# A change to a kernel

A Trainium2 kernel in raw Bass. Each change is traced through the code before it is run; then its result is given, and at the end why.

## The inputs

From the reference program:

~~~python
kernel_name = 'mk_adj_resnorm_d2_adj_r2_100cc3'
~~~

The reference program's inputs, by name, type and shape:

~~~text
x: float32 [8, 1024, 64]
adj: float32 [1024, 1024]
L0_gnn_weight: float32 [320, 64]
L0_gnn_bias: float32 [64]
L1_gnn_Wh: float32 [8, 64, 128]
L1_gnn_bh: float32 [8, 128]
L1_gnn_W_out: float32 [1024, 64]
L1_gnn_b_out: float32 [64]
~~~

## The kernel

This version passes the check below. Parts that the changes do not touch are left out, as marked.

~~~python
from contextlib import ExitStack
import concourse.bass as bass
from concourse import mybir
P = 128
ALU = mybir.AluOpType
ACT = mybir.ActivationFunctionType
F32 = mybir.dt.float32
F32R = mybir.dt.float32r
I32 = mybir.dt.int32
AX_X = mybir.AxisListType.X
NEG_INF = -1e16
NEVER = 1e30
LOWEST = -3e38
SLOPE = 0.01
EPS = 1e-5
BANK = 512
class Job:
    def __init__(self, pair, odd, shift=0):
        n = odd + shift
        self.pair = pair + n // 2
        self.odd = n % 2
        self.at = (pair, odd)
    def back(self, n):
        return Job(self.at[0], self.at[1], -n)
    def count(self, each, plus=0):
        return self.pair * (2 * each) + (self.odd * each + plus)
def wait(eng, sem, value):
    if isinstance(value, int) and value <= 0:
        return
    eng.wait_ge(sem, value)
def program(nc, x, adj, w0, b0, wh, bh, wout, bout, out):
    B, N, C = x.shape
    H, _, D = wh.shape
    NT = N // P
    HT = NT // 2
    JOBS1 = B * H
    JOBS = JOBS1 + B
    assert 2 * C == P and D == P and N == 2 * BANK and H % 2 == 0 and B % 2 == 0
    with ExitStack() as ctx:
        def sb(name, shape, dt=F32, to=ctx):
            return to.enter_context(nc.sbuf_tensor(name, shape, dt))
        def sem(name):
            return ctx.enter_context(nc.semaphore(name))
        x1_dram = nc.dram_tensor("x1_scratch", [B, P, NT * C], F32, kind="Internal").ap()
# ... lines 45 to 57 left out
def prologue(nc, ctx, sem, env):
    x, adj, w0, b0, wh, bh, bout = (env[k] for k in ("x", "adj", "w0", "b0", "wh", "bh", "bout"))
    B, N, C, H, NT = (env[k] for k in ("B", "N", "C", "H", "NT"))
# ... lines 61 to 63 left out
    BC = B * C
    NP = B // 2
    assert B == NT and B == H
    with ExitStack() as tmp:
        def sb(name, shape, dt=F32):
            return tmp.enter_context(nc.sbuf_tensor(name, shape, dt))
        bank = tmp.enter_context(nc.psum_tensor("pro_psum", [P, 8, BANK], F32))
# ... lines 71 to 83 left out
        stat = sb("stat", [P, 2, 4, B])
# ... lines 85 to 119 left out
        s_x1 = sem("p_x1")
# ... lines 121 to 134 left out
        def adj_banks(t):
            return bank[:, 2 * (t % 2):2 * (t % 2) + 2, :].rearrange("p a (j n) -> p (a j) n", n=P)
        def x1_banks(t):
            return bank[:, 4 + 2 * (t % 2):6 + 2 * (t % 2), :].rearrange("p a (b n) -> p (a b) n", n=P)
        def u_banks(t):
            return bank[:, 4 * (t % 2):4 * (t % 2) + 4, 0:4 * C].rearrange("p b (k n) -> p b k n", k=2)
        m_bank = bank[:, 6, :].rearrange("p (h k c) -> p h k c", k=2, c=C)
        @block.sync
        def _(sp):
            for t in range(NT):
                sp.dma_start(graph[:, t, :], adj[t * P:(t + 1) * P, :]).then_inc(s_adj[t], 16)
            for t in range(NT):
                sp.wait_ge(s_x1, t + 1)
                sp.dma_start(x1_dram.rearrange("b p (t c) -> p t b c", c=C)[:, t], x1[:, t % 2, :, 0]
                             ).then_inc(s_st[t % 2], 16)
            sp.wait_ge(s_mlo, 1)
            sp.dma_start(m_now[:].bitcast(F32), m_table[:, 0].bitcast(F32).rearrange("p k c -> p (k c)")
                         ).then_inc(s_mfirst, 16)
            for k in range(2):
                sp.wait_ge(s_st[k], 16 * (NT // 2))
            sp.wait_ge(s_mfirst, 16)
        @block.scalar
        def _(act):
            for k in range(2):
                act.dma_start(wk[k * C:(k + 1) * C], w0.rearrange("(k c) o -> c k o", c=C)).then_inc(s_wk, 16)
            for b in range(B):
                act.dma_start(x0[:, :, b * C:(b + 1) * C],
                              x[b].rearrange("(t p) c -> p t c", p=P)).then_inc(s_x[b // 2], 16)
            act.dma_start(bias0[:], b0.rearrange("(a c) -> a c", a=1).broadcast_to([P, C])).then_inc(s_w, 16)
            act.dma_start(out_bias[:], bout.rearrange("(a c) -> a c", a=1).broadcast_to([P, C])).then_inc(s_w, 16)
            act.dma_start(w_rows, wh.rearrange("h c d -> c h d")).then_inc(s_w, 16)
            act.dma_start(bias_rows[:], bh).then_inc(s_w, 16)
# ... lines 167 to 188 left out
            def high_part(t):
                act.wait_ge(s_t1, t + 1)
                nc.scalar.activation(x_hi[:, :, t * P:(t + 1) * P], x1_banks(t), ACT.Copy).then_inc(s_hi, 1)
# ... lines 192 to 198 left out
        @block.gpsimd
        def _(pool):
            nc.gpsimd.memset(ident[:], 0.0)
            nc.gpsimd.memset(wbd[:], 0.0)
            nc.gpsimd.memset(sel[:], 0.0)
            nc.gpsimd.memset(half[:], -0.5).then_inc(s_blank, 1)
            pool.wait_ge(s_blank, 1)
            nc.gpsimd.affine_select(out=ident[:], in_=ident[:], compare_op=ALU.not_equal, fill=1.0, base=0,
                                    pattern=[[-1, P]], channel_multiplier=1).then_inc(s_id, 1)
            pool.wait_ge(s_w, 64)
            for t in range(NT):
                pool.wait_ge(s_ud, t + 1)
                nc.gpsimd.tensor_tensor(x0[:, t].rearrange("p (b c) -> p b c", b=B),
                                        x0[:, t].rearrange("p (b c) -> p b c", b=B),
                                        bias0[:].rearrange("p (a c) -> p a c", a=1).broadcast_to([P, B, C]),
                                        ALU.add).then_inc(s_own, 1)
            for t in range(NT):
                pool.wait_ge(s_sum, t + 1)
                nc.gpsimd.tensor_scalar(stat[:, t % 2, 1], stat[:, t % 2, 0], -1.0 / C, 0.0,
                                        ALU.mult, ALU.add).then_inc(s_lp, 1)
                pool.wait_ge(s_ssq, t + 1)
                nc.gpsimd.tensor_scalar(stat[:, t % 2, 3], stat[:, t % 2, 2], 1.0 / C, EPS,
                                        ALU.mult, ALU.add).then_inc(s_lp, 1)
                pool.wait_ge(s_lp, 3 * t + 2)
                nc.gpsimd.tensor_tensor(stat[:, t % 2, 3], stat[:, t % 2, 3], half[:], ALU.pow).then_inc(s_lp, 1)
        @block.vector
        def _(dve):
            dve.wait_ge(s_id, 1)
            nc.vector.tensor_tensor(dup[:], ident[:, 0:C], ident[:, C:P], ALU.add).then_inc(s_setup, 1)
            dve.wait_ge(s_setup, 1)
            for k in range(2):
# ... lines 230 to 235 left out
            for k, part in enumerate(diagonal):
                nc.vector.tensor_tensor(wbd[part, 2, k, :], wk[part, 1, :], wk[part, 3, :], ALU.add).then_inc(s_wbd, 1)
                nc.vector.tensor_tensor(wbd[part, 1, k, :], wk[part, 2, :], wk[part, 4, :], ALU.add).then_inc(s_wbd, 1)
            dve.wait_ge(s_wbd, 4)
            for k, part in enumerate(diagonal):
# ... lines 241 to 243 left out
            for k, part in enumerate(diagonal):
                nc.vector.tensor_tensor(wbd[part, 1, k, :], wbd[part, 1, k, :], wbd[part, 1, k, :],
                                        ALU.add).then_inc(s_wbd, 1)
            for t in range(NT):
                dve.wait_ge(s_ahi, t + 1)
# ... lines 249 to 257 left out
            for t in range(NT):
                nc.vector.tensor_reduce(lows[:, t:t + 1], graph[:, t, :], AX_X, ALU.min).then_inc(s_bad, 1)
                dve.wait_ge(s_vhi, t + 1)
                nc.vector.tensor_tensor(v_lo[:, t], bank[:, t % 2, :], v_hi[:, t].bitcast(F32),
                                        ALU.subtract).then_inc(s_vlo, 1)
            for t in range(NT):
                nc.vector.tensor_tensor(diag_tiles[:, t, :], graph[:, t, t * P:(t + 1) * P], ident[:],
                                        ALU.mult).then_inc(s_bad, 1)
            dve.wait_ge(s_bad, 2 * NT)
            nc.vector.reduce_sum(diag[:], diag_tiles, AX_X).then_inc(s_bad, 1)
            nc.vector.tensor_reduce(bad[:, 0:1], lows[:], AX_X, ALU.min).then_inc(s_bad, 1)
            dve.wait_ge(s_bad, 2 * NT + 2)
            nc.vector.tensor_reduce(bad[:, 1:2], diag[:], AX_X, ALU.min).then_inc(s_bad, 1)
            nc.vector.tensor_scalar(bad[:, 2:3], bad[:, 0:1], 0.0, None, ALU.is_lt).then_inc(s_bad, 1)
            dve.wait_ge(s_bad, 2 * NT + 4)
            nc.vector.scalar_tensor_tensor(out=bad[:, 3:4], in0=bad[:, 1:2], scalar=0.0, in1=bad[:, 2:3],
                                           op0=ALU.is_le, op1=ALU.max).then_inc(s_bad, 1)
            def residual(t):
                dve.wait_ge(s_av, NT + t + 1)
                if t == 0:
                    dve.wait_ge(s_own, NT)
                nc.vector.tensor_tensor(resid[:, t % 2].rearrange("p b c -> p (b c)"), bank[:, t % 2, :], x0[:, t],
                                        ALU.add).then_inc(s_r, 1)
                dve.wait_ge(s_r, t + 1)
                nc.vector.reduce_sum(stat[:, t % 2, 0], resid[:, t % 2], AX_X).then_inc(s_sum, 1)
            def low_part(t):
                dve.wait_ge(s_hi, t + 1)
                nc.vector.tensor_tensor(x_lo[:, :, t * P:(t + 1) * P], x1_banks(t),
                                        x_hi[:, :, t * P:(t + 1) * P].bitcast(F32), ALU.subtract).then_inc(s_lo, 1)
            residual(0)
            for t in range(NT):
                k = t % 2
                dve.wait_ge(s_lp, 3 * t + 1)
                if t >= 1:
                    dve.wait_ge(s_x1, t)
                nc.vector.tensor_tensor(cen[:, k], resid[:, k],
                                        stat[:, k, 1].rearrange("p (b c) -> p b c", c=1).broadcast_to([P, B, C]),
                                        ALU.add).then_inc(s_cen, 1)
                if t >= 2:
                    low_part(t - 2)
                if t == 0:
# ... lines 299 to 301 left out
                    dve.wait_ge(s_badt, 1)
                    nc.vector.tensor_reduce(badrow[:], bank[0:1, 2, 0:P], AX_X, ALU.max).then_inc(s_bad, 1)
                    dve.wait_ge(s_bad, 2 * NT + 6)
                    nc.vector.tensor_copy(general[0:1, :], badrow[:]).then_inc(s_bad, 1)
                dve.wait_ge(s_sq, t + 1)
                nc.vector.reduce_sum(stat[:, k, 2], sq[:, k], AX_X).then_inc(s_ssq, 1)
                if t + 1 < NT:
                    residual(t + 1)
# ... lines 310 to 315 left out
                nc.vector.tensor_tensor(x1[:, k], cen[:, k].rearrange("p b (k c) -> p b k c", k=1).broadcast_to([P, B, 2, C]),
                                        stat[:, k, 3].rearrange("p (b k c) -> p b k c", c=1, k=1).broadcast_to([P, B, 2, C]),
                                        ALU.mult).then_inc(s_x1, 1)
            low_part(NT - 1)
        @block.tensor
        def _(pe):
# ... lines 322 to 371 left out
            def turn_x1(t):
                pe.wait_ge(s_x1, t + 1)
                if t >= 2:
                    pe.wait_ge(s_lo, t - 1)
                for b in range(B):
                    last = nc.tensor.transpose(x1_banks(t)[:, b, :], x1[:, t % 2, b].rearrange("p k c -> p (k c)"),
                                               ident[:])
                last.then_inc(s_t1, 1)
# ... lines 380 to 395 left out
def attention(nc, ctx, sem, env):
    wh, wout, out = (env[k] for k in ("wh", "wout", "out"))
    B, N, C, H, D, NT, HT, JOBS1, JOBS = (env[k] for k in ("B", "N", "C", "H", "D", "NT", "HT", "JOBS1", "JOBS"))
# ... lines 399 to 401 left out
    def sb(name, shape, dt=F32):
        return ctx.enter_context(nc.sbuf_tensor(name, shape, dt))
    def ps(name, shape):
        return ctx.enter_context(nc.psum_tensor(name, shape, F32))
# ... lines 406 to 427 left out
    recip = sb("recip", [P, 2, NT])
    fin, fin2 = (head_neg[:, k].rearrange("p (t c) -> p t c", c=C) for k in range(2))
    x1_b, y_out = (head_act[:, k].rearrange("p (t c) -> p t c", c=C) for k in range(2))
    h_now = m_table[:].rearrange("p h k c -> p (h k c)").bitcast(F32)
    stat = sb("fstat", [P, 4, NT])
    idle = sb("idle", [P, NT])
    consts = sb("consts", [P, 5, NT])
    s_scores = sem("scores_ready")
    s_gated = sem("gated_ready")
    s_shift = sem("shift_ready")
    s_exp = sem("exp_ready")
    s_prob = sem("prob_ready")
    s_turned = sem("turned_ready")
    s_prob_t = sem("prob_t_ready")
    s_mixed = sem("mixed_ready")
    s_recip = sem("recip_ready")
    s_rst = sem("recip_stored")
    s_rbc = [sem(f"recip_spread{a}") for a in range(2)]
    s_norm = sem("mixed_n_ready")
    s_post = sem("post_product_ready")
    s_raw = sem("head_split_ready")
    s_act = sem("head_act_ready")
    s_out1 = sem("wout_product_ready")
    s_acc = sem("h_acc_ready")
    s_zero = sem("h_acc_zeroed")
    s_y = sem("y_product_ready")
    s_yraw = sem("y_raw_ready")
    s_yhi = sem("y_high_ready")
    s_ylow = sem("y_low_ready")
    s_ylo = [sem(f"y_low_moved{k}") for k in range(2)]
    s_h = sem("h_product_ready")
    s_hhi = sem("h_high_ready")
    s_hlo = sem("h_low_ready")
    s_hsp = sem("h_parts_spread")
    s_hrow = sem("h_rows_product_ready")
    s_hrc = sem("h_rows_ready")
    s_fin = sem("fin_ready")
    s_fd = sem("final_steps_dve")
    s_fs = sem("final_sums")
    s_fp = sem("final_steps_pool")
    s_m = sem("m_loaded")
    s_xr = [sem(f"x_rows_loaded{k}") for k in range(2)]
    s_wl = [sem(f"w_loaded{k}") for k in range(2)]
    s_x1 = sem("x1_b_loaded")
    s_store = sem("out_stored")
    s_consts = sem("consts_ready")
    s_gen = sem("general_dve")
    def kind(n):
        return 0 if n < 0 or n >= JOBS else 1 if n < JOBS1 else 2
    def run(eng, body):
        def one(n):
            body(Job(n // 2, n % 2), kind(n + 1), kind(n), kind(n - 1), kind(n - 2))
        for n in range(2):
            one(n)
        with eng.Fori(1, JOBS1 // 2 - 1) as pair:
            for odd in range(2):
                body(Job(pair, odd), 1, 1, 1, 1)
        for n in range(JOBS1 - 2, JOBS1 + 2):
            one(n)
        with eng.Fori(JOBS1 // 2 + 1, JOBS // 2 - 1) as pair:
            for odd in range(2):
                body(Job(pair, odd), 2, 2, 2, 2)
        for n in range(JOBS - 2, JOBS + 2):
            one(n)
    def pair_ahead(job):
        return job.odd == 0 and not (isinstance(job.pair, int) and job.pair >= JOBS1 // 2 - 1)
    def own_rows(job):
        return slice(job.odd * C, (job.odd + 1) * C)
    def batch(job, k):
        return job.pair // (H // 2) if k == 1 else (job.pair - JOBS1 // 2) * 2 + job.odd
    def head(job):
        return (job.pair % (H // 2)) * 2 + job.odd
    recip_dram = nc.dram_tensor("recip_scratch", [2, N], F32, kind="Internal").ap()
    block = ctx.enter_context(nc.Block())
    @block.sync
    def _(sp):
        def load_m(pair):
            sp.wait_ge(s_y, pair * 2)
            sp.dma_start(m_now[:].bitcast(F32),
                         m_table[:, pair % (H // 2)].bitcast(F32).rearrange("p k c -> p (k c)")).then_inc(s_m, 16)
        def move_low(job):
            sp.wait_ge(s_ylow, job.count(2, 2))
            other = slice((1 - job.odd) * C, (2 - job.odd) * C)
            sp.dma_start(y_parts[other, job.odd].bitcast(F32), y_raw[own_rows(job), :]).then_inc(s_ylo[job.odd], 16)
        def load_rows(job):
            wait(sp, s_mixed, job.count(2, -2))
            sp.dma_start(x_rows[:, job.odd], x1_dram[batch(job, 1)]).then_inc(s_xr[job.odd], 16)
        def load_weights(job):
            wait(sp, s_out1, job.count(1, -1))
            sp.dma_start(bias_now[:, job.odd], head_bias[:, head(job)]).then_inc(s_wl[job.odd], 16)
            for k in range(2):
                sp.dma_start(w_now[k * C:(k + 1) * C, job.odd], wh[head(job)]).then_inc(s_wl[job.odd], 16)
            sp.dma_start(wout_now[:, job.odd], wout.rearrange("(h d) c -> h d c", h=H)[head(job)]
                         ).then_inc(s_wl[job.odd], 16)
        def spread_recip(job, a):
            row = recip_dram[job.odd, a * BANK:(a + 1) * BANK]
            sp.wait_ge(s_recip, job.count(2, a + 1))
            with nc.allow_non_contiguous_dma(reason="512 numbers"):
                sp.dma_start(row.rearrange("(t p) -> p t", p=P), recip[:, job.odd, a * HT:(a + 1) * HT]
                             ).then_inc(s_rst, 16)
            sp.wait_ge(s_rst, job.count(32, 16 * a + 16))
            sp.dma_start(recip_b[:, a], row.rearrange("(k n) -> k n", k=1).broadcast_to([P, BANK])
                         ).then_inc(s_rbc[a], 16)
        def body(job, nxt, now, bef, bef2):
            if now == 1 and pair_ahead(job):
                load_m(job.pair + 1)
            if now == 1:
                load_rows(job)
            if bef:
                spread_recip(job.back(1), 1)
            if nxt == 1:
                move_low(job.back(-1))
            if now == 1:
                load_weights(job)
            if now:
                spread_recip(job, 0)
            if bef2 == 2:
                j2 = job.back(2)
                b = batch(j2, 2)
                sp.wait_ge(s_fd, j2.count(5, 5 - 5 * JOBS1))
                sp.dma_start(out[b].rearrange("(t p) c -> p t c", p=P), y_out).then_inc(s_store, 16)
            if bef == 2:
                j1 = job.back(1)
                if isinstance(j1.pair, int) and j1.pair == JOBS1 // 2 and j1.odd == 0:
                    sp.wait_ge(s_out1, JOBS1)
                wait(sp, s_fd, j1.count(5, 0 - 5 * JOBS1))
                sp.dma_start(x1_b.rearrange("p t c -> p (t c)"), x1_dram[batch(j1, 2)]).then_inc(s_x1, 16)
        move_low(Job(0, 0))
        run(sp, body)
        sp.wait_ge(s_store, 16 * B)
    @block.tensor
    def _(pe):
        def y_product(pair, a):
            cols = slice(a * BANK, (a + 1) * BANK)
            b = pair // (H // 2)
            nc.tensor.matmul(small[:], m_now[:], x_hi[:, b, cols], start=True, stop=False)
            nc.tensor.matmul(small[:], m_now[:], x_lo[:, b, cols], start=False, stop=True).then_inc(s_y, 1)
        def h_product(job, a):
            b = batch(job, 2)
            pe.wait_ge(s_acc, b * H + H)
            nc.tensor.matmul(small[:], sel[:, a], h_acc[:, b], start=True, stop=True).then_inc(s_h, 1)
        def post_product(job, k, a):
            pe.wait_ge(s_norm, job.count(2, a + 1))
            if k == 1:
                pe.wait_ge(s_wl[job.odd], job.pair * 64 + 64)
                nc.tensor.matmul(small[:], w_now[:, job.odd], mixed_n[:], start=True,
                                 stop=True).then_inc(s_post, 1)
            else:
                for i in range(HT):
                    last = nc.tensor.matmul(small[:, i * C:(i + 1) * C], mixed_n[:, i * P:(i + 1) * P],
                                            dup[:], start=True, stop=True)
                last.then_inc(s_post, 1)
        def post_free(job, k, a):
            if k == 1:
                wait(pe, s_raw, job.count(2, a + 1))
            elif k == 2:
                pe.wait_ge(s_fin, job.count(2, a + 1 - 2 * JOBS1))
        def body(job, nxt, now, bef, bef2):
            j1, j2, jn = job.back(1), job.back(2), job.back(-1)
            def mix(t):
                a, pair = t // HT, t % HT
                if pair == 0:
                    pe.wait_ge(s_prob_t, j1.count(NT, a * HT + HT))
                    wait(pe, s_norm, j1.count(2, a))
                if t == 0:
                    if bef == 1:
                        pe.wait_ge(s_xr[j1.odd], j1.pair * 16 + 16)
                    else:
                        pe.wait_ge(s_hrc, j1.count(1, 1 - JOBS1))
                for e in range(2):
                    m = 2 * pair + e
                    last = nc.tensor.matmul(mixed[e * C:(e + 1) * C, :], x_rows[:, j1.odd, m * C:(m + 1) * C],
                                            prob_t[:, a, m, :], start=(pair == 0), stop=(pair == HT - 1))
                if pair == HT - 1:
                    last.then_inc(s_mixed, 1)
            for t in range(NT):
                if bef and t % HT == HT - 1:
                    mix(t)
                if now:
                    wait(pe, s_gated, job.count(NT, t - 1))
                    if t == 0 and now == 1:
                        pe.wait_ge(s_yhi, job.count(1, 1))
# ... lines 610 to 622 left out
                if (t >= 3 and now) or (t < 3 and bef):
                    pe.wait_ge(s_prob, job.count(NT, t - 2))
                    wait(pe, s_prob_t, job.count(NT, t - 3))
                    for m in range(NT):
                        last = nc.tensor.transpose(turned[:, m, :], prob[:, (t - 3) % 4, m * P:(m + 1) * P], ident[:])
                    last.then_inc(s_turned, 1)
                if t == 1 and bef2:
                    post_free(j2, bef2, 0)
                    post_product(j2, bef2, 1)
                if t == 3 and bef2 == 1:
                    pe.wait_ge(s_act, j2.count(2, 2))
                    for a in range(2):
                        last = nc.tensor.matmul(small[a * C:(a + 1) * C, :], wout_now[:, j2.odd], head_act[:, a],
                                                start=True, stop=True)
                    last.then_inc(s_out1, 1)
                if t == 3 and now == 2:
                    if bef2 == 1:
                        pe.wait_ge(s_acc, j2.count(1, 1))
                    else:
                        post_free(j2, bef2, 1)
                    for i in range(HT):
                        last = nc.tensor.transpose(small[:, i * P:(i + 1) * P], h_now[:, i * P:(i + 1) * P], ident[:])
                    last.then_inc(s_hrow, 1)
                if t == (4 if nxt == 2 else 5) and bef2 == 1:
                    pe.wait_ge(s_acc, j2.count(1, 1))
                if t in (5, 6) and now == 1 and pair_ahead(job):
                    if t == 5:
                        pe.wait_ge(s_m, job.pair * 16 + 16)
                    else:
                        pe.wait_ge(s_yraw, job.pair * 2 + 3)
                    y_product(job.pair + 1, t - 5)
                if t in (4, 5) and nxt == 2:
                    if t == 4 and now == 2:
                        pe.wait_ge(s_hrc, job.count(1, 1 - JOBS1))
                    wait(pe, s_hhi, jn.count(2, t - 4 - 2 * JOBS1))
                    h_product(jn, t - 4)
                if t == 7 and bef:
                    if now == 1 and pair_ahead(job):
                        pe.wait_ge(s_yraw, job.pair * 2 + 4)
                    elif nxt == 2:
                        pe.wait_ge(s_hhi, jn.count(2, 2 - 2 * JOBS1))
                    elif nxt == 0:
                        post_free(j2, bef2, 1)
                        if now == 2:
                            pe.wait_ge(s_hrc, job.count(1, 1 - JOBS1))
                    post_product(j1, bef, 0)
                if bef and t % HT == 0:
                    mix(t)
# ... lines 671 to 675 left out
    def _(act):
        def y_copy(pair, a):
            act.wait_ge(s_y, pair * 2 + (a + 1))
            nc.scalar.activation(y_raw[:, a * BANK:(a + 1) * BANK], small[:], ACT.Copy).then_inc(s_yraw, 1)
        def y_high(job):
            rows = own_rows(job)
            act.wait_ge(s_yraw, job.pair * 2 + 2)
            nc.scalar.activation(y_parts[rows, job.odd], y_raw[rows, :], ACT.Copy).then_inc(s_yhi, 1)
        def h_high(job, a):
            cols = slice(a * BANK, (a + 1) * BANK)
            act.wait_ge(s_h, job.count(2, a + 1 - 2 * JOBS1))
            wait(act, s_hrow, job.count(1, -JOBS1))
            rows = slice(a * C, (a + 1) * C)
            nc.scalar.activation(h_now[rows, :], small[rows, :], ACT.Copy)
            nc.scalar.activation(y_parts[:, job.odd, cols], small[:], ACT.Copy)
            if isinstance(job.pair, int) and job.pair == JOBS1 // 2 and job.odd == 0:
                act.wait_ge(s_ylo[1], JOBS1 // 2 * 16)
            wait(act, s_hlo, job.count(2, a - 1 - 2 * JOBS1))
            nc.scalar.activation(y_raw[:, cols], small[:], ACT.Copy).then_inc(s_hhi, 1)
        def head_out(job, a):
            act.wait_ge(s_post, job.count(2, a + 1))
            wait(act, s_out1, job.count(1, 0))
            nc.scalar.activation(head_act[:, a], small[:], ACT.Relu, bias=bias_now[:, job.odd, 0:1], scale=1.0)
            nc.scalar.activation(head_neg[:, a], small[:], ACT.Relu, bias=bias_now[:, job.odd, 1:2],
                                 scale=-SLOPE).then_inc(s_raw, 1)
        def body(job, nxt, now, bef, bef2):
            j1, j2, jn = job.back(1), job.back(2), job.back(-1)
            for t in range(NT):
                if (t >= 1 and now) or (t < 1 and bef):
                    act.wait_ge(s_shift, job.count(NT, t))
                    wait(act, s_turned, job.count(NT, t - 4))
                    k = (t - 1) % NT
                    nc.scalar.activation(prob[:, k % 4], gated[:, k % 2], ACT.Exp, bias=neg_max[:, k:k + 1],
                                         scale=1.0).then_inc(s_exp, 1)
                if (t >= 3 and now) or (t < 3 and bef):
                    k = (t - 3) % NT
                    act.wait_ge(s_turned, job.count(NT, t - 2))
                    if k % HT == 0:
                        wait(act, s_mixed, (job if t >= 3 else j1).count(2, k // HT - 1))
                    nc.scalar.activation(prob_t[:, k // HT, :, (k % HT) * P:(k % HT + 1) * P], turned[:],
                                         ACT.Copy).then_inc(s_prob_t, 1)
                if t == 1 and bef2 == 1:
                    head_out(j2, 1)
                if t == 3 and now == 2:
                    act.wait_ge(s_hrow, job.count(1, 1 - JOBS1))
                    act.wait_ge(s_mixed, job.count(2, -2))
                    nc.scalar.activation(x_rows[:, job.odd].rearrange("p (a i c) -> p i a c", a=2, c=C),
                                         small[:].rearrange("p (i a c) -> p i a c", a=2, c=C),
                                         ACT.Copy).then_inc(s_hrc, 1)
                if t == 1 and nxt == 1:
                    y_high(jn)
                if t in (5, 6) and now == 1 and pair_ahead(job):
                    if t == 5:
                        act.wait_ge(s_ylo[1], job.pair * 16 + 16)
                    y_copy(job.pair + 1, t - 5)
                if t in (4, 5) and nxt == 2:
                    h_high(jn, t - 4)
                if t == 7 and bef == 1:
                    head_out(j1, 0)
        for a in range(2):
            y_copy(0, a)
        y_high(Job(0, 0))
        run(act, body)
    @block.gpsimd
    def _(pool):
        nc.gpsimd.memset(h_acc[:], 0.0).then_inc(s_zero, 1)
        for k, value in enumerate((-1.0, -0.5, -1.0 / C, 1.0 / C, EPS)):
            nc.gpsimd.memset(consts[:, k], value).then_inc(s_consts, 1)
        pool.wait_ge(s_consts, 5)
        def y_low(job, a, shifts):
            rows, cols = own_rows(job), slice(a * BANK, (a + 1) * BANK)
            pool.wait_ge(s_yhi, job.count(1, 1))
            wait(pool, s_shift, shifts)
            nc.gpsimd.tensor_tensor(y_raw[rows, cols], y_raw[rows, cols], y_parts[rows, job.odd, cols].bitcast(F32),
                                    ALU.subtract).then_inc(s_ylow, 1)
            pool.wait_ge(s_ylow, job.count(2, a + 1))
        def h_low(job, a, shifts):
            cols = slice(a * BANK, (a + 1) * BANK)
            pool.wait_ge(s_hsp, job.count(4, 2 * a + 2 - 4 * JOBS1))
            pool.wait_ge(s_shift, shifts)
            nc.gpsimd.tensor_tensor(y_parts[C:P, job.odd, cols], y_raw[C:P, cols],
                                    y_parts[C:P, job.odd, cols].bitcast(F32), ALU.subtract).then_inc(s_hlo, 1)
            pool.wait_ge(s_hlo, job.count(2, a + 1 - 2 * JOBS1))
        def leaky(job, a):
            pool.wait_ge(s_raw, job.count(2, a + 1))
            nc.gpsimd.tensor_tensor(head_act[:, a], head_act[:, a], head_neg[:, a], ALU.subtract).then_inc(s_act, 1)
        def body(job, nxt, now, bef, bef2):
            j1, j2, jn = job.back(1), job.back(2), job.back(-1)
            for t in range(NT):
                if now:
                    pool.wait_ge(s_gated, job.count(NT, t + 1))
                    nc.gpsimd.tensor_tensor(neg_max[:, t:t + 1], row_max[:, t:t + 1], consts[:, 0, 0:1], ALU.mult)
                    nc.gpsimd.tensor_scalar(mask_at[:, t:t + 1], row_max[:, t:t + 1], 0.0, NEVER, ALU.is_le,
                                            ALU.mult).then_inc(s_shift, 1)
                if t in (2, 3) and nxt == 1:
                    y_low(jn, t - 2, job.count(NT, t + 1))
                if t == 2 and bef2 == 1:
                    leaky(j2, 1)
                if t in (4, 5) and nxt == 2:
                    h_low(jn, t - 4, job.count(NT, t + 1))
                if t == 7 and bef == 1:
                    leaky(j1, 0)
                if bef2 == 2 and t == 3:
                    pool.wait_ge(s_fs, j2.count(2, 1 - 2 * JOBS1))
                    nc.gpsimd.tensor_tensor(stat[:, 1], stat[:, 0], consts[:, 2], ALU.mult).then_inc(s_fp, 1)
                if bef2 == 2 and t == 4:
                    pool.wait_ge(s_fs, j2.count(2, 2 - 2 * JOBS1))
                    nc.gpsimd.tensor_tensor(stat[:, 3], stat[:, 2], consts[:, 3], ALU.mult).then_inc(s_fp, 1)
                    pool.wait_ge(s_fp, j2.count(4, 2 - 4 * JOBS1))
                    nc.gpsimd.tensor_tensor(stat[:, 3], stat[:, 3], consts[:, 4], ALU.add).then_inc(s_fp, 1)
                    pool.wait_ge(s_fp, j2.count(4, 3 - 4 * JOBS1))
                    nc.gpsimd.tensor_tensor(stat[:, 3], stat[:, 3], consts[:, 1], ALU.pow).then_inc(s_fp, 1)
        for a in range(2):
            y_low(Job(0, 0), a, 0)
        run(pool, body)
    @block.vector
    def _(dve):
        def h_parts(job, a):
            cols = slice(a * BANK, (a + 1) * BANK)
            dve.wait_ge(s_hhi, job.count(2, a + 1 - 2 * JOBS1))
            nc.vector.tensor_scalar(x_hi[:, batch(job, 2), cols], y_parts[:, job.odd, cols].bitcast(F32), 1.0, None,
                                    ALU.mult).then_inc(s_hsp, 1)
            nc.vector.tensor_tensor(x_lo[:, batch(job, 2), cols], y_raw[:, cols],
                                    y_parts[:, job.odd, cols].bitcast(F32), ALU.subtract).then_inc(s_hsp, 1)
        def reciprocals(job, a):
            dve.wait_ge(s_prob, job.count(NT, a * HT + HT))
            cols = slice(a * HT, (a + 1) * HT)
            nc.vector.reciprocal(recip[:, job.odd, cols], row_sum[:, job.odd, cols]).then_inc(s_recip, 1)
        def normalise(job, a):
            dve.wait_ge(s_mixed, job.count(2, a + 1))
            dve.wait_ge(s_rbc[a], job.count(16, 16))
            wait(dve, s_post, job.count(2, a))
            nc.vector.tensor_tensor(mixed_n[:], mixed[:], recip_b[:, a], ALU.mult).then_inc(s_norm, 1)
        def accumulate(job):
            dve.wait_ge(s_out1, job.count(1, 1))
            wait(dve, s_acc, job.count(1, 0))
            b = batch(job, 1)
            nc.vector.tensor_tensor(h_acc[:, b], small[:], h_acc[:, b], ALU.add).then_inc(s_acc, 1)
        def final_rows(job, a):
            dve.wait_ge(s_post, job.count(2, a + 1))
            if isinstance(job.pair, int):
                wait(dve, s_fd, job.count(5, 1 - 5 * JOBS1 - 5))
            else:
                dve.wait_ge(s_gated, job.count(NT, 2 * NT))
            nc.vector.tensor_tensor(fin[:, a * HT:(a + 1) * HT, :],
                                    small[:, 0:HT * C].rearrange("p (t c) -> p t c", c=C),
                                    out_bias[:].rearrange("p (a c) -> p a c", a=1).broadcast_to([P, HT, C]),
                                    ALU.add).then_inc(s_fin, 1)
        def spread(row):
            return row.rearrange("p (t c) -> p t c", c=1).broadcast_to([P, NT, C])
        def final_steps(job, part):
            n = job.count(1, -JOBS1)
            if part == 0:
                dve.wait_ge(s_fin, n * 2 + 2)
                wait(dve, s_fd, n * 5)
                nc.vector.scalar_tensor_tensor(out=fin2, in0=fin, scalar=SLOPE, in1=fin, op0=ALU.mult,
                                               op1=ALU.max).then_inc(s_fd, 1)
                dve.wait_ge(s_fd, n * 5 + 1)
                dve.wait_ge(s_x1, n * 16 + 16)
                nc.vector.tensor_tensor(fin2, fin2, x1_b, ALU.add).then_inc(s_fd, 1)
                dve.wait_ge(s_fd, n * 5 + 2)
                nc.vector.reduce_sum(stat[:, 0], fin2, AX_X).then_inc(s_fs, 1)
            elif part == 1:
                dve.wait_ge(s_fp, n * 4 + 1)
                dve.wait_ge(s_fs, n * 2 + 1)
                nc.vector.tensor_tensor(fin2, fin2, spread(stat[:, 1]), ALU.add).then_inc(s_fd, 1)
                dve.wait_ge(s_fd, n * 5 + 3)
                wait(dve, s_store, n * 16)
                nc.vector.tensor_tensor(y_out, fin2, fin2, ALU.mult).then_inc(s_fd, 1)
                dve.wait_ge(s_fd, n * 5 + 4)
                nc.vector.reduce_sum(stat[:, 2], y_out, AX_X).then_inc(s_fs, 1)
            else:
                dve.wait_ge(s_fp, n * 4 + 4)
                dve.wait_ge(s_fs, n * 2 + 2)
                nc.vector.tensor_tensor(y_out, fin2, spread(stat[:, 3]), ALU.mult).then_inc(s_fd, 1)
        def pipeline(general_graph):
            def body(job, nxt, now, bef, bef2):
                j1, j2, jn = job.back(1), job.back(2), job.back(-1)
                for t in range(NT):
                    if t == 2 and bef:
                        reciprocals(j1, 1)
                    if t == 6 and now:
                        reciprocals(job, 0)
                    if (t >= 2 and now) or (t < 2 and bef):
                        k = (t - 2) % NT
                        dve.wait_ge(s_exp, job.count(NT, t - 1))
                        nc.vector.scalar_tensor_tensor(
                            out=prob[:, k % 4], in0=gated[:, k % 2], scalar=mask_at[:, k:k + 1], in1=prob[:, k % 4],
                            op0=ALU.not_equal, op1=ALU.mult,
                            accum_out=row_sum[:, (job if t >= 2 else j1).odd, k:k + 1]).then_inc(s_prob, 1)
                    if t == 0 and bef2:
                        normalise(j2, 1)
                    if t == 0 and bef2 == 2:
                        final_rows(j2, 0)
                    if t == 2 and bef2 == 2:
                        final_rows(j2, 1)
                    if t == 3 and bef2 == 2:
                        final_steps(j2, 0)
                    if t == (4 if nxt == 2 else 5) and bef2 == 1:
                        accumulate(j2)
                    if t == 4 and bef:
                        normalise(j1, 0)
                    if t == 4 and bef2 == 2:
                        final_steps(j2, 1)
                    if t in (5, 6) and nxt == 2:
                        h_parts(jn, t - 5)
                    if t == 6 and bef2 == 2:
                        final_steps(j2, 2)
                    if now:
                        n = job.count(2 * NT, 2 * t)
                        dve.wait_ge(s_scores, job.count(NT, t + 1))
                        wait(dve, s_prob, job.count(NT, t - 1))
                        nc.vector.memset(idle[:, t:t + 1], 0.0)
                        ins = nc.vector.tensor_tensor_reduce(
                            out=gated[:, t % 2], in0=scores[:, t % 2], in1=graph[:, t], scale=1.0, scalar=LOWEST,
                            op0=ALU.mult, op1=ALU.max, accum_out=row_max[:, t:t + 1])
                        if not general_graph:
                            ins.then_inc(s_gated, 1)
                        else:
                            ins.then_inc(s_gen, 1)
                            dve.wait_ge(s_gen, n + 1)
                            zeros = prob[:, t % 4]
                            nc.vector.tensor_scalar(zeros, gated[:, t % 2], 0.0, NEG_INF, ALU.is_equal,
                                                    ALU.mult).then_inc(s_gen, 1)
                            dve.wait_ge(s_gen, n + 2)
                            nc.vector.memset(idle[:, t:t + 1], 0.0)
                            nc.vector.tensor_tensor_reduce(
                                out=gated[:, t % 2], in0=gated[:, t % 2], in1=zeros, scale=1.0, scalar=LOWEST,
                                op0=ALU.add, op1=ALU.max, accum_out=row_max[:, t:t + 1]).then_inc(s_gated, 1)
            run(dve, body)
        dve.wait_ge(s_zero, 1)
        flag = dve.value_load(general[0:1, 0:1], min_val=0, max_val=1)
        with dve.If(flag == 0):
            pipeline(False)
        with dve.Else():
            pipeline(True)
_INS = ['x', 'adj', 'L0_gnn_weight', 'L0_gnn_bias', 'L1_gnn_Wh', 'L1_gnn_bh', 'L1_gnn_W_out', 'L1_gnn_b_out']
def kernel(**inputs):
# ... lines 914 to 919 left out
    for name in _INS:
        a = _np.ascontiguousarray(inputs[name])
        arrays[f"in_{name}"] = a
        args.append(nc.dram_tensor(f"in_{name}", a.shape, _mybir.dt.from_np(a.dtype), kind="ExternalInput").ap())
    args.append(nc.dram_tensor("out_0", inputs['x'].shape, _mybir.dt.float32, kind="ExternalOutput").ap())
    program(nc, *args)
    r = _run(nc, [arrays], core_ids=[0])
    return r.results[0]["out_0"]
~~~

## The check

Each version is built for the chip and then run in the instruction-level simulator with its race detector on. The run must end, and the outputs must be finite and agree with the reference within bounds. A version can fail by a data race, a semaphore race, a deadlock, NaN or inf, wrong values, a read of memory that it has not written, or a refusal by the build. The simulator fills memory that was never written with NaN and refuses most reads of bytes that still belong to an earlier tile. The race detector takes semaphore waits and drains, with what follows from them, as order. Queue order serves between TensorE's matmuls and transposes, except in the row-tile case below; on another engine it does not order a compute instruction's write after an earlier compute instruction's read, whatever the distance. It also counts as data races, when nothing orders them, two engines on one PSUM bank and 32-partition quadrant, reads included; two matmuls from different row tiles of one tiling mode into one bank and quadrant; and two Pool instructions in which different Q7 cores both read or both write the same 16 partitions, the cores being counted from each operand's start partition. A wait on an engine's compute instruction covers its earlier compute instructions. Most reads of SBUF or PSUM bytes last written under another tensor's name are refused, padding included.

## Change 1, to the kernel above

~~~diff
--- before.py
+++ after.py
@@ -463,7 +463,6 @@
     s_hrc = sem("h_rows_ready")
     s_fin = sem("fin_ready")
     s_fd = sem("final_steps_dve")
-    s_fs = sem("final_sums")
     s_fp = sem("final_steps_pool")
     s_m = sem("m_loaded")
     s_xr = [sem(f"x_rows_loaded{k}") for k in range(2)]
@@ -544,13 +543,13 @@
             if bef2 == 2:
                 j2 = job.back(2)
                 b = batch(j2, 2)
-                sp.wait_ge(s_fd, j2.count(5, 5 - 5 * JOBS1))
+                sp.wait_ge(s_fp, j2.count(8, 8 - 8 * JOBS1))
                 sp.dma_start(out[b].rearrange("(t p) c -> p t c", p=P), y_out).then_inc(s_store, 16)
             if bef == 2:
                 j1 = job.back(1)
                 if isinstance(j1.pair, int) and j1.pair == JOBS1 // 2 and j1.odd == 0:
                     sp.wait_ge(s_out1, JOBS1)
-                wait(sp, s_fd, j1.count(5, 0 - 5 * JOBS1))
+                wait(sp, s_fp, j1.count(8, 0 - 8 * JOBS1))
                 sp.dma_start(x1_b.rearrange("p t c -> p (t c)"), x1_dram[batch(j1, 2)]).then_inc(s_x1, 16)
         move_low(Job(0, 0))
         run(sp, body)
@@ -759,6 +758,31 @@
         def leaky(job, a):
             pool.wait_ge(s_raw, job.count(2, a + 1))
             nc.gpsimd.tensor_tensor(head_act[:, a], head_act[:, a], head_neg[:, a], ALU.subtract).then_inc(s_act, 1)
+        def spread(row):
+            return row.rearrange("p (t c) -> p t c", c=1).broadcast_to([P, NT, C])
+        def final_step(job, part):
+            n = job.count(1, -JOBS1)
+            if part == 0:
+                pool.wait_ge(s_fd, n * 3 + 1)
+                pool.wait_ge(s_x1, n * 16 + 16)
+                nc.gpsimd.tensor_tensor(fin2, fin2, x1_b, ALU.add).then_inc(s_fp, 1)
+            elif part == 1:
+                pool.wait_ge(s_fd, n * 3 + 2)
+                nc.gpsimd.tensor_tensor(stat[:, 1], stat[:, 0], consts[:, 2], ALU.mult).then_inc(s_fp, 1)
+                pool.wait_ge(s_fp, n * 8 + 2)
+                nc.gpsimd.tensor_tensor(fin2, fin2, spread(stat[:, 1]), ALU.add).then_inc(s_fp, 1)
+                pool.wait_ge(s_fp, n * 8 + 3)
+                wait(pool, s_store, n * 16)
+                nc.gpsimd.tensor_tensor(y_out, fin2, fin2, ALU.mult).then_inc(s_fp, 1)
+            else:
+                pool.wait_ge(s_fd, n * 3 + 3)
+                nc.gpsimd.tensor_tensor(stat[:, 3], stat[:, 2], consts[:, 3], ALU.mult).then_inc(s_fp, 1)
+                pool.wait_ge(s_fp, n * 8 + 5)
+                nc.gpsimd.tensor_tensor(stat[:, 3], stat[:, 3], consts[:, 4], ALU.add).then_inc(s_fp, 1)
+                pool.wait_ge(s_fp, n * 8 + 6)
+                nc.gpsimd.tensor_tensor(stat[:, 3], stat[:, 3], consts[:, 1], ALU.pow).then_inc(s_fp, 1)
+                pool.wait_ge(s_fp, n * 8 + 7)
+                nc.gpsimd.tensor_tensor(y_out, fin2, spread(stat[:, 3]), ALU.mult).then_inc(s_fp, 1)
         def body(job, nxt, now, bef, bef2):
             j1, j2, jn = job.back(1), job.back(2), job.back(-1)
             for t in range(NT):
@@ -775,16 +799,8 @@
                     h_low(jn, t - 4, job.count(NT, t + 1))
                 if t == 7 and bef == 1:
                     leaky(j1, 0)
-                if bef2 == 2 and t == 3:
-                    pool.wait_ge(s_fs, j2.count(2, 1 - 2 * JOBS1))
-                    nc.gpsimd.tensor_tensor(stat[:, 1], stat[:, 0], consts[:, 2], ALU.mult).then_inc(s_fp, 1)
-                if bef2 == 2 and t == 4:
-                    pool.wait_ge(s_fs, j2.count(2, 2 - 2 * JOBS1))
-                    nc.gpsimd.tensor_tensor(stat[:, 3], stat[:, 2], consts[:, 3], ALU.mult).then_inc(s_fp, 1)
-                    pool.wait_ge(s_fp, j2.count(4, 2 - 4 * JOBS1))
-                    nc.gpsimd.tensor_tensor(stat[:, 3], stat[:, 3], consts[:, 4], ALU.add).then_inc(s_fp, 1)
-                    pool.wait_ge(s_fp, j2.count(4, 3 - 4 * JOBS1))
-                    nc.gpsimd.tensor_tensor(stat[:, 3], stat[:, 3], consts[:, 1], ALU.pow).then_inc(s_fp, 1)
+                if bef2 == 2 and t in (3, 4, 5):
+                    final_step(j2, t - 3)
         for a in range(2):
             y_low(Job(0, 0), a, 0)
         run(pool, body)
@@ -814,40 +830,26 @@
         def final_rows(job, a):
             dve.wait_ge(s_post, job.count(2, a + 1))
             if isinstance(job.pair, int):
-                wait(dve, s_fd, job.count(5, 1 - 5 * JOBS1 - 5))
+                wait(dve, s_fd, job.count(3, 1 - 3 * JOBS1 - 3))
             else:
                 dve.wait_ge(s_gated, job.count(NT, 2 * NT))
             nc.vector.tensor_tensor(fin[:, a * HT:(a + 1) * HT, :],
                                     small[:, 0:HT * C].rearrange("p (t c) -> p t c", c=C),
                                     out_bias[:].rearrange("p (a c) -> p a c", a=1).broadcast_to([P, HT, C]),
                                     ALU.add).then_inc(s_fin, 1)
-        def spread(row):
-            return row.rearrange("p (t c) -> p t c", c=1).broadcast_to([P, NT, C])
-        def final_steps(job, part):
+        def final_step(job, part):
             n = job.count(1, -JOBS1)
             if part == 0:
                 dve.wait_ge(s_fin, n * 2 + 2)
-                wait(dve, s_fd, n * 5)
+                wait(dve, s_fp, n * 8)
                 nc.vector.scalar_tensor_tensor(out=fin2, in0=fin, scalar=SLOPE, in1=fin, op0=ALU.mult,
                                                op1=ALU.max).then_inc(s_fd, 1)
-                dve.wait_ge(s_fd, n * 5 + 1)
-                dve.wait_ge(s_x1, n * 16 + 16)
-                nc.vector.tensor_tensor(fin2, fin2, x1_b, ALU.add).then_inc(s_fd, 1)
-                dve.wait_ge(s_fd, n * 5 + 2)
-                nc.vector.reduce_sum(stat[:, 0], fin2, AX_X).then_inc(s_fs, 1)
             elif part == 1:
-                dve.wait_ge(s_fp, n * 4 + 1)
-                dve.wait_ge(s_fs, n * 2 + 1)
-                nc.vector.tensor_tensor(fin2, fin2, spread(stat[:, 1]), ALU.add).then_inc(s_fd, 1)
-                dve.wait_ge(s_fd, n * 5 + 3)
-                wait(dve, s_store, n * 16)
-                nc.vector.tensor_tensor(y_out, fin2, fin2, ALU.mult).then_inc(s_fd, 1)
-                dve.wait_ge(s_fd, n * 5 + 4)
-                nc.vector.reduce_sum(stat[:, 2], y_out, AX_X).then_inc(s_fs, 1)
+                dve.wait_ge(s_fp, n * 8 + 1)
+                nc.vector.reduce_sum(stat[:, 0], fin2, AX_X).then_inc(s_fd, 1)
             else:
-                dve.wait_ge(s_fp, n * 4 + 4)
-                dve.wait_ge(s_fs, n * 2 + 2)
-                nc.vector.tensor_tensor(y_out, fin2, spread(stat[:, 3]), ALU.mult).then_inc(s_fd, 1)
+                dve.wait_ge(s_fp, n * 8 + 4)
+                nc.vector.reduce_sum(stat[:, 2], y_out, AX_X).then_inc(s_fd, 1)
         def pipeline(general_graph):
             def body(job, nxt, now, bef, bef2):
                 j1, j2, jn = job.back(1), job.back(2), job.back(-1)
@@ -869,18 +871,14 @@
                         final_rows(j2, 0)
                     if t == 2 and bef2 == 2:
                         final_rows(j2, 1)
-                    if t == 3 and bef2 == 2:
-                        final_steps(j2, 0)
+                    if t in (3, 4, 5) and bef2 == 2:
+                        final_step(j2, t - 3)
                     if t == (4 if nxt == 2 else 5) and bef2 == 1:
                         accumulate(j2)
                     if t == 4 and bef:
                         normalise(j1, 0)
-                    if t == 4 and bef2 == 2:
-                        final_steps(j2, 1)
                     if t in (5, 6) and nxt == 2:
                         h_parts(jn, t - 5)
-                    if t == 6 and bef2 == 2:
-                        final_steps(j2, 2)
                     if now:
                         n = job.count(2 * NT, 2 * t)
                         dve.wait_ge(s_scores, job.count(NT, t + 1))
~~~

### Trace

1. Hunks in order.
 - Semaphores: `s_fs` is dropped; `s_fd`, `s_fp` remain.
 - Sync: the `out` store and the `x1_b` load wait on `s_fp` with 8 per job instead of `s_fd` with 5.
 - Pool: a new `final_step` on `fin2`, `x1_b`, `y_out`, `stat`, `consts`, in three parts.
 - Pool body: the old blocks at t = 3 and t = 4 become `if bef2 == 2 and t in (3, 4, 5)`, placed after `h_low` and `leaky`.
 - DVE: `final_rows` waits on `s_fd` with 3 per job; `final_step` keeps the leaky maximum and two `reduce_sum`s.
 - DVE body: parts at t = 3, 4, 5, where the last was at t = 6. The call stands ahead of `accumulate`, `normalise` and `h_parts`.

2. Sizes. In `prologue`, `assert B == NT and B == H`; with N = 1024 and P = 128, NT = 8, so B = H = 8, JOBS1 = 64, JOBS = 72. Output jobs are 64..71, n = 0..7. `job.count(each, plus)` is job number × each + plus.

3. Do the new counts add up? Pool per job: part 0 gives 1; part 1 gives `stat[:, 1]`, `fin2`, `y_out`, so 2, 3, 4; part 2 gives 5, 6, 7, 8. Its waits `n * 8 + 2`, `+ 3`, `+ 5`, `+ 6`, `+ 7` each name the instruction just before. DVE per job: 1, 2, 3 on `s_fd`, with Pool waits `n * 3 + 1`, `+ 2`, `+ 3`. DVE waits `n * 8 + 1` (fin2 plus x1_b) and `n * 8 + 4` (the square). For n = 0 the values are 1..8 and 1..3; for n = 2 they are 17..24 and 7..9; for n = 7, 57..64 and 22..24. The counts agree.

4. Is the store ordered? For job 64 the sync engine waits 8 × 64 + 8 − 512 = 8, the final multiply into `y_out`. The load for job 65 waits 8 × 65 − 512 = 8 as well, after Pool's read of `x1_b` at count 1. For job 64 that value is 0, skipped or trivially met, with `sp.wait_ge(s_out1, JOBS1)` ordering the aliased `head_act[:, 0]`. Closed.

5. Is `fin2` safe across jobs? DVE part 0 overwrites it after `wait(dve, s_fp, n * 8)`, which covers Pool's last read at count 8 of the previous job. For n = 0 the alias `head_neg[:, 1]` was read by Pool's `leaky`. Its `s_act` gates PE's `s_out1`, and DVE's `accumulate` for job 63 waits on `s_out1` in body(65), before body(66). Closed.

6. Is `fin` safe? `final_rows` for job 65 waits 3 × 65 + 1 − 192 − 3 = 1, the read in part 0 of job 64. In the dynamic loop it waits `s_gated` at `job.count(NT, 2 * NT)`, the last gated product of the body before, which follows that body's part 0 on DVE. Closed.

7. `stat` and `y_out`. DVE's write of `stat[:, 0]` follows `s_fp >= 8n + 1`, past Pool's old read. The write of `stat[:, 2]` follows `8n + 4`. Pool's second write of `y_out` follows `s_fd >= 3n + 3`, the reduction that reads it; its first write follows `wait(pool, s_store, n * 16)`. The operands are SBUF only, so the Trainium skill's PSUM page, which bars GpSimd from PSUM, is not offended.

8. Queue positions: can both engines progress with the new part times? Take body(66), the first with `bef2 == 2`: j2 = 64, n = 0, now = 2, nxt = kind(67) = 2, jn = 67.
 At t = 3 DVE runs part 0 (`s_fd` = 1), then the gated product. Pool passes `s_gated` for t = 3, issues the shift, then part 0. It needs `s_x1 >= 16`; the sync engine issued that load in body(65), whose `spread_recip(job, 0)` needed only DVE's t = 6 of body(65). `s_fp` becomes 1.

9. At t = 4 DVE reaches part 1: `dve.wait_ge(s_fp, n * 8 + 1)` is met, and `s_fd` becomes 2. It goes on to the gated product of t = 4. Pool at t = 4 passes `s_gated`, issues the shift, and then comes `if t in (4, 5) and nxt == 2: h_low(jn, t - 4, ...)`. This stands before `if bef2 == 2 and t in (3, 4, 5): final_step(j2, t - 3)`.

10. What does `h_low(67, 0)` wait for? `pool.wait_ge(s_hsp, job.count(4, 2 * a + 2 - 4 * JOBS1))` = 4 × 67 + 2 − 256 = 14. `h_parts` gives 4 per output job; those for 64, 65, 66 ran in bodies 63, 64, 65 and give 12. The values 13 and 14 come only from `h_parts(67, 0)`, run by DVE in body(66) under `if t in (5, 6) and nxt == 2`, hence at t = 5.

11. Can DVE reach that `h_parts`? At t = 5 its order is the `prob` product for k = 3, then `if t in (3, 4, 5) and bef2 == 2: final_step(j2, t - 3)`, then `h_parts(jn, t - 5)`. Part 2 begins with `dve.wait_ge(s_fp, n * 8 + 4)` = 4. `s_fp` stands at 1; 2, 3 and 4 come from Pool's part 1 at t = 4, queued behind `h_low(67, 0)`.
 The cycle: DVE waits for `s_fp` = 4 before the instructions that raise `s_hsp` to 14; Pool waits for `s_hsp` = 14 before those that raise `s_fp` to 4.

12. Does anything else raise either semaphore? `s_fp` is incremented only in Pool's `final_step`, `s_hsp` only in DVE's `h_parts`. Neither engine can pass its blocked wait in its own stream. Before the change the last DVE part stood at t = 6, after both `h_parts` calls, and the t = 4 part needed only Pool's t = 3 product, so the cycle was absent. Both branches of `general_graph` share this code. The left-out lines of `body` belong to PE and cannot supply these increments.

13. Does anything fail earlier? Bodies 0..65 run no final part, and their unchanged waits order the aliases. In body(66), the accesses up to the blocked waits are ordered by steps 4 to 8. No new tensor is allocated and no new name is read before its write.

14. Weighing: the counts and data orderings hold, but the new positions in body(66) close a wait cycle on every schedule. The simulator is expected to stop with DVE at `s_fp >= 4` and Pool at `s_hsp >= 14`.

Verdict before the run: it deadlocks (chance of passing: 3 in 100).

### Result

The version deadlocked.

~~~text
DeadlockException: Deadlock detected!
simulate(): machine quiescent with 14 timeline(s) still parked — deadlock:
  Core 0: DVE waits for PL, PL waits for DVE.
  The program has branches, so an instruction said to be still to come may never run.
  Core 0: DVE is stuck at I-6020 (TensorReduce, kernel.py:852): final_steps_pool (Sem183) is 1 and must be >= 4. PL I-5009 (TensorTensor, kernel.py:768) adds 1 on each pass of its loop, and PL is stuck in that loop at I-5020; 47 more instructions would add to it.
  Core 0: PL is stuck at I-5020 (EventSemaphore, just before kernel.py:755): h_parts_spread (Sem178) is 12 and must be >= 14. DVE I-6038 (TensorScalarPtr, kernel.py:812) would add 1, but comes 3 instructions after I-6020, where DVE is stuck; 35 more instructions would add to it.
  Core 0: PE is stuck at I-3109 (Matmult, kernel.py:617): gated_ready (Sem151) is 533 and must be >= 534. DVE I-8320 (ISA, kernel.py:887) adds 1 on each pass of its loop, and DVE 
~~~

## Trying a fix

Step 11 found this cycle: DVE at `final_steps_pool` 1 of 4, Pool at `h_parts_spread` 12 of 14; PE's 533 of 534 follows, and the message is cut there. DVE's last part must follow `h_parts`; moving Pool's parts ahead would leave `h_low` unordered after them across Q7 cores.

~~~diff
--- before.py
+++ after.py
@@ -872,5 +872,5 @@
                     if t == 2 and bef2 == 2:
                         final_rows(j2, 1)
-                    if t in (3, 4, 5) and bef2 == 2:
+                    if t in (3, 4) and bef2 == 2:
                         final_step(j2, t - 3)
                     if t == (4 if nxt == 2 else 5) and bef2 == 1:
@@ -880,4 +880,6 @@
                     if t in (5, 6) and nxt == 2:
                         h_parts(jn, t - 5)
+                    if t == 5 and bef2 == 2:
+                        final_step(j2, 2)
                     if now:
                         n = job.count(2 * NT, 2 * t)
~~~

`h_parts(67, 0)` now raises `s_hsp` to 14 before DVE waits for `s_fp` = 4, so Pool can pass `h_low` and run part 1. Pool's t = 5 `h_low` needs only DVE's t = 6 `h_parts`, which no longer waits on anything behind it. Counts stay the same, and each `h_low` still waits on a shift issued after the previous final part. The risk is a race or a wait through left-out PE lines that the deadlock hid; it looks small. Chance of passing: 88 in 100.

The patched version passed the check.

The pass confirms that the cycle is gone and the counts and orderings hold in the simulator; the patched version was not run on a chip. The patch cures the fault and gives up no part of the change. Three wordings need correcting. "must follow `h_parts`" is too strong: placing only Pool's part 1 ahead of the t = 4 `h_low`, with part 2 left behind the t = 5 `h_low`, would also open the cycle. On moving Pool's parts ahead, "unordered after them" fits only part 2's last multiply: DVE's `s_fp` wait before `h_parts` orders the earlier parts. "needs only DVE's t = 6 `h_parts`" omits `pool.wait_ge(s_shift, shifts)`.

## Why change 1 failed

The deciding rule comes from the code: an instruction behind a blocked wait on its engine's stream cannot run, so two waits on two engines never end when each stands ahead of the increments that the other is for. Before the change, the last DVE part stood at t = 6, after both `h_parts` calls, and the t = 4 part needed from Pool only the t = 3 product. A chip would hang too (not run); the Trainium skill's page on debugging hangs names unsatisfiable semaphore waits as a cause.

The trace in hindsight. The forecast was right. Steps 10 and 11 decided it.

Step 6 is false in one place: "`final_rows` for job 65 waits 3 × 65 + 1 − 192 − 3 = 1". Job 65 is handled in body(67), inside the `Fori` over pairs 33 and 34, so its pair is not an int and the wait is `s_gated` at 8 × 65 + 16 = 536. The `s_fd` form serves jobs 68 to 71, starting at 3 × 68 + 1 − 195 = 10. The ordering conclusion stands.

The patched version, with the same counts and the same waits, settles the conclusions of steps 3 to 7 for the simulator.

To carry over. When steps are moved between engines or to other places in an engine's stream, list each engine's waits and increments in program order, across neighbouring values of t (here Pool was blocked at t = 4 and DVE at t = 5), and check that no wait stands before an increment that another engine needs, directly or through further engines, in order to reach the increment which that wait is for.
